# A change to a kernel

A Trainium2 kernel in Tile for eight cores. Each change is traced through the code before it is run; then its result is given, and at the end why.

## The inputs

From the reference program:

~~~python
kernel_name = 'mk_adj_resnorm_d4_adj_512_a15b75'
~~~

The reference program's inputs, by name, type and shape, before any split over the cores:

~~~text
x: bfloat16 [128, 128, 512]
adj: bfloat16 [128, 128]
L0_gnn_b: bfloat16 [128]
L1_gnn_Wq: bfloat16 [512, 512]
L1_gnn_bq: bfloat16 [512]
L1_gnn_Wk: bfloat16 [512, 512]
L1_gnn_bk: bfloat16 [512]
L1_gnn_Wv: bfloat16 [512, 512]
L1_gnn_bv: bfloat16 [512]
L1_gnn_Wo: bfloat16 [512, 512]
L1_gnn_bo: bfloat16 [512]
L2_gnn_W: bfloat16 [512, 512]
L2_gnn_a: bfloat16 [1024, 1]
L2_gnn_beta: bfloat16 [1]
L3_gnn_weight: bfloat16 [512, 512]
L3_gnn_bias: bfloat16 [512]
~~~

## The kernel

This version passes the check below.

~~~python
import functools
import heapq
from concourse import bass, mybir
from concourse.masks import make_identity
BF = mybir.dt.bfloat16
F32 = mybir.dt.float32
ACTF = mybir.ActivationFunctionType
ALU = mybir.AluOpType
AX = mybir.AxisListType
NB = 16
EPS = 1e-5
URGENCY = {
    "3b": 6564, "a": -18008, "ab": 7349, "am": -7876, "at": -1710, "av": 3366, "b1": 3633, "b2": 10417,
    "b3": -10668, "b4": -2325, "bc": 10871, "bd": -8441, "bm": -7919, "c1": -6611, "c2": 7546, "c3": -5544,
    "c4": -4375, "cbc": 13354, "cbt": -10181, "cf": -1758, "d2": -4476, "dg": -2985, "dr": 15572, "e": 1454,
    "e0": 4651, "e1": -35127, "em": -4254, "en": -8689, "ep": -15508, "f": 10609, "g0": 3154, "g1": -818,
    "gc": 12475, "gt": -7218, "h2": -10660, "h3": 15810, "h4": -12379, "i0": -4958, "i1": 866, "j2": -5060,
    "j4": -2894, "k": 21850, "k1": 3685, "k2": -7097, "k3": 12228, "k4": -7835, "k5": 5607, "kc": -11789,
    "m": -12639, "n0": -5881, "n1": -16096, "oc": -9607, "oc0": 4846, "oc1": 11760, "od": 4558, "om": 6832,
    "opn": -11253, "ot": -4094, "ot0": -20710, "ot1": 12020, "ou": 602, "p2": 31183, "pc": -1664, "pt": 12510,
    "q": -16440, "qc": -3969, "r2": 18154, "r3": 198, "r4": -4571, "rf": -3824, "s1": -5242, "s2": -9611,
    "sc": -18486, "sd": 3264, "sm": 1272, "snd": 10376, "sp": -38829, "t": -14633, "t0": 3594, "t1": -1534,
    "u": -7930, "v": 23766, "vc": 3224, "w": 22518, "wc0": -12445, "wc1": -3069, "wd": -3060, "wm": -2078,
    "wo": -8164, "wt0": 6154, "wt1": -3575, "x1": 12043, "x2": 26043, "x3": 6258, "xb": 22351, "xc": 7800,
    "xt": -17689, "y": -10014, "yc": 12627, "yt": -16539, "z3": -8210, "z4": -5392,
}
PACE = (1664, 8253, 14616, 43733, 24710, 9363, 18849, 12811, 11545, 28085, 25044, 43976, 47624, 92976, 92189, 83172)
GROUPS = ((0, 1), (1, 1), (2, 2), (4, 4), (8, 4), (12, 4))
GROUP = [(gi, b - s) for gi, (s, n) in enumerate(GROUPS) for b in range(s, s + n)]
ROUNDS = ((0, 5), (5, 5), (10, 6))
IN_DRAM = (4, 9, 10, 11)
def plan(NB, T, RES, jitter, pace, lat=200, same=130, M=262):
    ops = {}
    def op(n, e, d, deps=(), al=None, fr=None, rel=0, lag=()):
        ops[n] = dict(e=e, d=d, deps=list(deps), al=al, fr=fr, rel=rel, lag=dict(lag))
    def use(tile, b, n, writer, *readers):
        if b >= n:
            ops[writer, b]["deps"] += [(r, b - n) for r in readers]
    XA = (4200, 4600, 9000, 12500, 17500, 20500)
    WA = {"q": 6200, "k": 7900, "v": 10600, "w": 14100, "o": 15800, "g": 19000}
    op("cbt", "PE", 100, [], al="cb", rel=8300)
    op("cbc", "ACT", 450, ["cbt"], fr="cb")
    op("k1", "DVE", 470, rel=6000)
    op("k2", "POOL", 505, ["k1"])
    op("k3", "DVE", 360, ["k2"])
    op("k4", "PE", 450, ["k3"], al="C")
    op("k5", "DVE", 560, ["k4"], fr="C")
    for c in "wo":
        for h in "01":
            op(c + "t" + h, "PE", 2 * M, [], al="C" + c + h, rel=WA[c])
            op(c + "c" + h, "ACT", 910, [c + "t" + h], fr="C" + c + h)
        op(c + "m", "PE", 450, [c + "c0", c + "c1"] + (["wd" if c == "o" else "cbc"]), al="C" + c)
        op(c + "d", "DVE", 80, [c + "m"], fr="C" + c)
    op("bm", "PE", 4 * M, ["cbc"], al="Cb", rel=WA["o"])
    op("bd", "DVE", 610, ["bm"], fr="Cb")
    op("sm", "PE", 350, ["od"], al="Cs")
    op("sd", "DVE", 150, ["sm"], fr="Cs")
    for n in list(ops):
        ops[n, 0] = ops.pop(n)
        ops[n, 0]["deps"] = [(d, 0) for d in ops[n, 0]["deps"]]
    for k, (s, n) in enumerate(ROUNDS):
        op(("opn", k), "POOL", 150)
    for b in range(NB):
        gi, i = GROUP[b]
        gs, gn = GROUPS[gi]
        o = lambda n, e, d, deps=(), **k: op((n, b), e, d, [x if isinstance(x, tuple) else (x, b) for x in deps], **k)
        o("a", "PE", M, al="A", rel=XA[gi])
        o("am", "DVE", 600, ["a"], fr="A")
        o("b1", "DVE", 605, rel=XA[gi])
        o("c1", "DVE", 75, ["b1"])
        if i == gn - 1:
            bs = range(gs, gs + gn)
            o("cf", "DVE", 530, [(n, c) for n in ("am", "c1") for c in bs])
            o("rf", "POOL", 790, [("c1", c) for c in bs])
        o("x1", "DVE", 325, [("rf", gs + gn - 1), ("cf", gs + gn - 1)])
        o("xt", "PE", M, ["x1"], al="XT")
        o("xc", "ACT", 480, ["xt"], fr="XT")
        o("xb", "POOL", 1110, ["x1", ("bd", 0)])
        if i == gn - 1:
            dep = [("xc", c) for c in bs]
            for oc in range(4):
                for n in "qk":
                    op((n, gi, oc), "PE", gn * M, dep + [("cbc", 0)], al=n, rel=WA[n])
                    op((n + "c", gi, oc), "ACT", 150 + 107 * gn, [(n, gi, oc)], fr=n)
        o("v", "PE", 4 * M, ["xc"], al="V", rel=WA["v"])
        o("vc", "ACT", 480, ["v"], fr="V")
        o("sc", "PE", 3 * M, [(n, gi, oc) for n in ("qc", "kc") for oc in range(4)], al="S")
        o("t0", "DVE", 840, ["sc"])
        o("t1", "DVE", 840, ["t0"], fr="S")
        o("g0", "POOL", 1000, ["t0"])
        o("g1", "POOL", 1000, ["t1", "g0"])
        o("e0", "ACT", 525, ["g0"])
        o("e1", "ACT", 525, ["g1"])
        o("pt", "PE", 2 * M, ["e0", "e1"], al="PT")
        o("pc", "ACT", 910, ["pt"], fr="PT")
        o("av", "PE", 300, ["pc", "vc"], al="AV")
        o("i0", "DVE", 90, ["av"])
        o("i1", "DVE", 90, ["av"])
        o("n0", "DVE", 340, ["i0"])
        o("n1", "DVE", 340, ["i1", "n0"], fr="AV")
        o("ot", "PE", M, ["n0", "n1"], al="OT")
        o("oc", "ACT", 480, ["ot"], fr="OT")
        o("wo", "PE", 5 * M, ["oc", "xb"], al="Z2")
        o("sp", "PE", 250, ["oc", ("wd", 0), ("od", 0), ("sd", 0)], al="SP")
        o("b2", "DVE", 603, ["wo"])
        o("c2", "DVE", 75, ["b2"])
        o("h2", "DVE", 69, ["c2"])
        o("s2", "DVE", 135, ["c2", "sp"], fr="SP")
        o("r2", "POOL", 510, ["h2"])
        o("j2", "POOL", 235, ["r2"])
        o("x2", "ACT", 670, ["j2"], fr="Z2")
        o("dg", "DVE", 225, ["s2", "r2"])
        o("s1", "POOL", 235, ["s2", "r2"])
        o("ep", "PE", 70, ["dg"], al="EP")
        o("y", "ACT", 255, ["ep", "s1"], fr="EP")
        o("e", "DVE", 205, ["y"])
        o("em", "DVE", 215, ["e"])
        o("en", "DVE", 70, ["em"])
        o("p2", "ACT", 390, ["en"])
        o("dr", "DVE", 75, ["p2"])
        o("d2", "DVE", 165, ["dr"])
        o("at", "PE", 70, ["d2"], al="AT")
        o("ab", "DVE", 205, ["at", ("k5", 0)], fr="AT")
        o("gt", "PE", M, ["ab", "x2"], al="GT")
        o("gc", "ACT", 480, ["gt"], fr="GT")
        o("u", "PE", 4 * M, ["gc"], al="U")
        o("t", "ACT", 480, ["u"])
        o("m", "DVE", 605, ["u", "t"], fr="U")
        o("w", "DVE", 205, ["t"])
        o("z3", "POOL", 1110, ["m", "w"])
        o("b3", "DVE", 603, ["z3"])
        o("c3", "DVE", 75, ["b3"])
        o("h3", "DVE", 69, ["c3"])
        o("r3", "POOL", 510, ["h3"])
        o("x3", "DVE", 330, ["r3"])
        o("3b", "POOL", 1110, ["x3"])
        o("yt", "PE", M, ["x3", ("k5", 0)], al="YT")
        o("yc", "ACT", 480, ["yt"], fr="YT")
        o("z4", "PE", 5 * M, ["yc", "3b"], al="Z4")
        o("b4", "DVE", 603, ["z4"])
        o("c4", "DVE", 75, ["b4"])
        o("h4", "DVE", 69, ["c4"])
        o("r4", "POOL", 510, ["h4"])
        o("j4", "POOL", 235, ["r4"])
        o("f", "ACT", 670, ["j4"], fr="Z4")
        o("snd", "POOL", 150, ["f"])
        o("bc", "DMA", 2950, ["snd"], lag={("snd", b): 400})
        o("ou", "DMA", 6350 if b in IN_DRAM else 3200, ["bc"], lag={("bc", b): 1400})
        for n, w, *r in (
            (3, "t0", "g1", "e1"), (3, "e0", "pt"), (3, "pc", "av"), (3, "vc", "av"), (3, "n0", "ot"), (3, "oc", "wo", "sp"),
            (4, "xb", "wo"), (4, "x2", "m", "gt"), (4, "dg", "ep"), (4, "s1", "y"), (4, "y", "e"), (4, "e", "em"), (4, "em", "p2"), (4, "en", "p2"), (4, "dr", "d2"), (4, "p2", "at"), (4, "d2", "at"),
            (4, "ab", "gt"), (3, "gc", "u"), (3, "t", "z3"), (3, "m", "z3"), (3, "z3", "x3"), (3, "x3", "3b", "yt"),
            (3, "3b", "z4"), (3, "yc", "z4"), (4, "f", "snd"),
        ):
            use(None, b, n, w, *r)
    for k, (s, n) in enumerate(ROUNDS):
        for b in range(s, s + n):
            ops["snd", b]["deps"].append(("opn", k))
            ops["snd", b]["lag"]["opn", k] = 2500
            if b > s:
                ops["snd", b]["deps"].append(("snd", b - 1))
        if k:
            late = [("bc", s - 1)] + [("ou", b) for b in range(s) if b not in IN_DRAM]
            ops["opn", k]["deps"] += late
            ops["opn", k]["lag"] = {d: 2200 for d in late}
    width = {"S": 2, "AV": 2}
    succ = {n: [] for n in ops}
    for n, x in ops.items():
        for d in x["deps"]:
            succ[d].append(n)
    @functools.lru_cache(None)
    def rest(n):
        x = ops[n]
        if n[0] == "ou":
            return n[1] * T
        return min((rest(s) - (ops[s]["lag"].get(n) or (lat if ops[s]["e"] != x["e"] else same)) for s in succ[n]), default=10**9) - x["d"]
    pri = {n: rest(n) + jitter.get(n[0], 0) + pace[GROUPS[n[1]][0] if len(n) == 3 else n[1]] + k * 0.001 for k, n in enumerate(ops)}
    indeg = {n: len(x["deps"]) for n, x in ops.items()}
    ready = {e: {} for e in ("PE", "DVE", "ACT", "POOL", "DMA")}
    end = {}
    for n, x in ops.items():
        if not x["deps"]:
            ready[x["e"]][n] = x["rel"]
    free = {e: 0 for e in ready}
    banks, bankfree = 8, []
    out = []
    ev = [0] + sorted({x["rel"] for x in ops.values()})
    left = len(ops)
    while left:
        if not ev:
            return None
        t = heapq.heappop(ev)
        while ev and ev[0] == t:
            heapq.heappop(ev)
        for k in [k for k in bankfree if k[0] <= t]:
            banks += k[1]
            bankfree.remove(k)
        for e in ready:
            if free[e] > t:
                continue
            best = None
            for n, r in ready[e].items():
                if r > t:
                    continue
                x = ops[n]
                if x["al"]:
                    wd = width.get(x["al"], 1)
                    late = x["al"] in ("Z2", "SP", "EP", "AT", "GT", "U", "YT", "Z4", "OT", "AV", "PT")
                    if banks - wd < (0 if late else RES):
                        continue
                if best is None or pri[n] < pri[best]:
                    best = n
            if best is None:
                continue
            n = best
            x = ops[n]
            del ready[e][n]
            f = t + x["d"]
            free[e] = f
            end[n] = f
            out.append((t, n))
            left -= 1
            heapq.heappush(ev, f)
            if x["al"]:
                banks -= width.get(x["al"], 1)
            if x["fr"]:
                bankfree.append((f + lat, width.get(x["fr"], 1)))
                heapq.heappush(ev, f + lat)
            for s in succ[n]:
                indeg[s] -= 1
                if indeg[s] == 0:
                    y = ops[s]
                    r = max([y["rel"]] + [end[d] + (y["lag"].get(d) or (lat if ops[d]["e"] != y["e"] else same)) for d in y["deps"]])
                    ready[y["e"]][s] = r
                    heapq.heappush(ev, r)
    return max(end.values()), out, end
def input_shard_spec():
    return {"x": (("core_a", "core_b", "hbm"), None, None)}
def kernel(tc, ins, outs):
    nc = tc.nc
    out = outs[0]
    v, a, pe, g = nc.vector, nc.scalar, nc.tensor, nc.gpsimd
    x = ins["x"]
    with (
        tc.sbuf_pool(name="const", bufs=1) as cp,
        tc.sbuf_pool(name="work", bufs=4) as wp,
        tc.sbuf_pool(name="mid", bufs=3) as mp,
        tc.tile_pool(name="land", bufs=1, space=bass.MemoryType.DRAM) as lp,
        tc.psum_pool(name="ps", bufs=8) as pp,
    ):
        ov = out[:, :, :].rearrange("(r s) n f -> r s n f", r=8)
        def bank(shape, dt):
            return pp.tile(shape, dt, name="bank")
        b0 = cp.tile([128, 1], BF, name="b0")
        g.dma_start(out=b0[:], in_=ins["L0_gnn_b"][:].rearrange("(p o) -> p o", o=1))
        adjn = cp.tile([128, 128], BF, name="adjn")
        nc.sync.dma_start(out=adjn[:], in_=ins["adj"][:, :])
        colb = cp.tile([24, 128], BF, name="colb")
        for i, key in enumerate(("L1_gnn_bq", "L1_gnn_bk", "L1_gnn_bv", "L1_gnn_bo")):
            a.dma_start(out=colb[4 * i : 4 * i + 4, :], in_=ins[key][:].rearrange("(c p) -> c p", p=128))
        a.dma_start(out=colb[16:24, :], in_=ins["L2_gnn_a"][:, :].rearrange("(c p) o -> c (p o)", p=128))
        xall = cp.tile([128, NB, 512], BF, name="xall")
        W = {}
        for nm in "qkvowg":
            W[nm] = cp.tile([128, 4, 512], BF, name=f"W{nm}")
        def loadx(gi):
            s, n = GROUPS[gi]
            nc.sync.dma_start(out=xall[:, s : s + n, :], in_=x[s : s + n].rearrange("b n f -> n b f"))
        def loadw(nm, key):
            nc.sync.dma_start(out=W[nm][:], in_=ins[key][:, :].rearrange("(c p) f -> p c f", p=128))
        loadx(0)
        loadx(1)
        loadw("q", "L1_gnn_Wq")
        loadw("k", "L1_gnn_Wk")
        loadx(2)
        loadw("v", "L1_gnn_Wv")
        loadx(3)
        loadw("w", "L2_gnn_W")
        loadw("o", "L1_gnn_Wo")
        loadx(4)
        loadw("g", "L3_gnn_weight")
        loadx(5)
        ident = cp.tile([128, 128], BF, name="ident")
        make_identity(nc, ident[:])
        bo_bc = cp.tile([128, 512], BF, name="bo_bc")
        g.dma_start(out=bo_bc[:], in_=ins["L1_gnn_bo"][:].partition_broadcast(128))
        b3_bc = cp.tile([128, 512], BF, name="b3_bc")
        g.dma_start(out=b3_bc[:], in_=ins["L3_gnn_bias"][:].partition_broadcast(128))
        beta = cp.tile([128, 1], BF, name="beta")
        g.dma_start(out=beta[:], in_=ins["L2_gnn_beta"][:].partition_broadcast(128))
        ones = cp.tile([128, 128], BF, name="ones")
        v.memset(ones[:], 1.0)
        mhalf = cp.tile([128, NB], F32, name="mhalf")
        v.memset(mhalf[:], -0.5)
        vbs = [cp.tile([128, 8, 65], BF, name=f"vb{i}") for i in range(3)]
        for vb in vbs:
            v.memset(vb[:, :, 64:65], 1.0)
        adjT = cp.tile([128, 128], BF, name="adjT")
        pt = bank([128, 8, 128], BF)
        pe.transpose(pt[:, 0, :], adjn[:], ident[:])
        v.tensor_copy(adjT[:], pt[:, 0, :])
        adjf = cp.tile([128, 128], F32, name="adjf")
        g.tensor_copy(adjf[:], adjn[:])
        mask = cp.tile([128, 128], F32, name="mask")
        g.tensor_scalar(mask[:], adjf[:], -1.0, 1.0, ALU.mult, ALU.add)
        g.tensor_scalar(mask[:], mask[:], -1e9, None, ALU.mult)
        identf = cp.tile([128, 128], F32, name="identf")
        g.tensor_copy(identf[:], ident[:])
        b0f = cp.tile([128, 1], F32, name="b0f")
        v.tensor_copy(b0f[:], b0[:])
        cb = cp.tile([128, 24], F32, name="cb")
        cbb = cp.tile([128, 24], BF, name="cbb")
        bq8 = cp.tile([128, 4], F32, name="bq8")
        acol = cp.tile([128, 4, 2], BF, name="acol")
        dram = [lp.tile([8, 128, 512], BF, name=f"land{i}", addr_space="Local") for i in range(len(IN_DRAM))]
        sbuf = [cp.tile([128, 8, 512], BF, name=f"every{i}") for i in range(4)]
        at_hand = [b for b in range(NB) if b not in IN_DRAM]
        def land(b):
            if b in IN_DRAM:
                return dram[IN_DRAM.index(b)][:]
            return sbuf[at_hand.index(b) % 4][:]
        mv1 = cp.tile([128, NB, 2], F32, name="mv1")
        amax = cp.tile([128, NB], F32, name="amax")
        c1 = cp.tile([128, NB], F32, name="c1")
        rs1 = cp.tile([128, NB], F32, name="rs1")
        xT = [cp.tile([128, 4, n, 128], BF, name=f"xT{i}") for i, (_, n) in enumerate(GROUPS)]
        qTs = [cp.tile([128, 4, n * 128], BF, name=f"qT{i}") for i, (_, n) in enumerate(GROUPS)]
        kTs = [cp.tile([128, 4, n * 128], BF, name=f"kT{i}") for i, (_, n) in enumerate(GROUPS)]
        D = [dict() for _ in range(NB)]
        K = {}
        def w(d, name, shape, dt=BF, pool=wp):
            d[name] = pool.tile(shape, dt, name=name)
            return d[name]
        def f_a(b):
            D[b]["A"] = bank([128, 512], F32)
            pe.matmul(D[b]["A"][:], lhsT=adjT[:], rhs=xall[:, b, :], start=True, stop=True)
        def f_am(b):
            v.reduce_max(amax[:, b : b + 1], D[b]["A"][:], AX.X)
        def f_b1(b):
            v.bn_stats(w(D[b], "st1", [128, 6], F32)[:], xall[:, b, :])
        def f_c1(b):
            v.bn_aggr(mv1[:, b, :], D[b]["st1"][:])
        def f_cf(b):
            s = GROUPS[GROUP[b][0]][0]
            bs = slice(s, b + 1)
            r0 = wp.tile([128, 4], F32, name="r0")
            r0 = r0[:, 0 : b + 1 - s]
            v.tensor_scalar(r0, amax[:, bs], b0f[:, 0:1], 0.0, ALU.add, ALU.max)
            m1 = wp.tile([128, 4], F32, name="m1")
            m1 = m1[:, 0 : b + 1 - s]
            v.tensor_tensor(m1, mv1[:, bs, 0], r0, ALU.add)
            v.tensor_tensor(c1[:, bs], m1, r0, ALU.subtract)
        def f_rf(b):
            s = GROUPS[GROUP[b][0]][0]
            bs = slice(s, b + 1)
            g.tensor_scalar(rs1[:, bs], mv1[:, bs, 1], EPS, None, ALU.add)
            g.tensor_tensor(rs1[:, bs], rs1[:, bs], mhalf[:, 0 : b + 1 - s], ALU.pow)
        def f_x1(b):
            v.tensor_scalar(xall[:, b, :], xall[:, b, :], c1[:, b : b + 1], rs1[:, b : b + 1], ALU.subtract, ALU.mult)
        def f_xt(b):
            pt = D[b]["xt"] = bank([128, 8, 128], BF)
            for c in range(4):
                pe.transpose(pt[:, c, :], xall[:, b, c * 128 : c * 128 + 128], ident[:])
        def f_xc(b):
            gi, i = GROUP[b]
            a.copy(xT[gi][:, :, i, :], D[b]["xt"][:, 0:4, :])
        def f_xb(b):
            g.tensor_tensor(w(D[b], "x1b", [128, 512])[:], xall[:, b, :], boe[:], ALU.add)
        def f_q(gi, oc):
            ps = K["q", gi, oc] = bank([128, GROUPS[gi][1] * 128], F32)
            for c in range(4):
                pe.matmul(ps[:], lhsT=W["q"][:, c, oc * 128 : oc * 128 + 128], rhs=xT[gi][:, c, :, :], start=(c == 0), stop=(c == 3))
        def f_qc(gi, oc):
            a.activation(qTs[gi][:, oc, :], K["q", gi, oc][:], ACTF.Identity, bias=bq8[:, oc : oc + 1], scale=0.125)
        def f_k(gi, oc):
            ps = K["k", gi, oc] = bank([128, GROUPS[gi][1] * 128], F32)
            for c in range(4):
                pe.matmul(ps[:], lhsT=W["k"][:, c, oc * 128 : oc * 128 + 128], rhs=xT[gi][:, c, :, :], start=(c == 0), stop=(c == 3))
        def f_kc(gi, oc):
            a.activation(kTs[gi][:, oc, :], K["k", gi, oc][:], ACTF.Identity, bias=cb[:, 4 + oc : 5 + oc], scale=1.0)
        def f_v(b):
            ps = D[b]["pv"] = bank([128, 512], F32)
            gi, i = GROUP[b]
            for c in range(4):
                pe.matmul(ps[:], lhsT=xT[gi][:, c, i, :], rhs=W["v"][:, c, :], start=(c == 0), stop=(c == 3))
        def f_vc(b):
            a.copy(vbs[b % 3][:, :, 0:64], D[b]["pv"][:].rearrange("p (h e) -> p h e", h=8))
        def f_sc(b):
            d = D[b]
            gi, i = GROUP[b]
            qT, kT = qTs[gi], kTs[gi]
            ns = slice(i * 128, i * 128 + 128)
            d["S"] = [bank([128, 4, 128], F32) for _ in range(2)]
            for hp in range(4):
                for hf in range(2):
                    pr = slice(hf * 64, hf * 64 + 64)
                    pe.matmul(d["S"][hf][:, hp, :], lhsT=qT[pr, hp, ns], rhs=kT[pr, hp, ns], start=True, stop=True)
            w(d, "nmx", [128, 2, 4], F32)
            w(d, "Sm", [128, 2, 4, 128], F32, mp)
            w(d, "P", [128, 2, 4, 128], BF, mp)
        def f_t(b, hf):
            d = D[b]
            for hp in range(4):
                v.tensor_tensor_reduce(d["Sm"][:, hf, hp, :], d["S"][hf][:, hp, :], mask[:], -1.0, 3.0e38, ALU.add, ALU.min, d["nmx"][:, hf, hp : hp + 1])
        def f_g(b, hf):
            d = D[b]
            g.tensor_tensor(d["Sm"][:, hf], d["nmx"][:, hf].unsqueeze(2).to_broadcast([128, 4, 128]), d["Sm"][:, hf], ALU.subtract)
        def f_e(b, hf):
            d = D[b]
            a.activation(d["P"][:, hf], d["Sm"][:, hf], ACTF.Exp)
        def f_pt(b):
            d = D[b]
            d["pt"] = bank([128, 8, 128], BF)
            for hf in range(2):
                for hp in range(4):
                    pe.transpose(d["pt"][:, hf * 4 + hp, :], d["P"][:, hf, hp, :], ident[:])
        def f_pc(b):
            d = D[b]
            a.copy(w(d, "PT", [128, 8, 128], BF, mp)[:], d["pt"][:])
        def f_av(b):
            d = D[b]
            d["po"] = [bank([128, 4, 65], F32) for _ in range(2)]
            for hf in range(2):
                for hp in range(4):
                    pe.matmul(d["po"][hf][:, hp, :], lhsT=d["PT"][:, hf * 4 + hp, :], rhs=vbs[b % 3][:, 2 * hp + hf, :], start=True, stop=True)
            w(d, "o", [128, 4, 2, 64], BF, mp)
        def f_i(b, hf):
            d = D[b]
            v.reciprocal(w(d, f"rsum{hf}", [128, 4, 1], F32)[:], d["po"][hf][:, :, 64:65])
        def f_n(b, hf):
            d = D[b]
            v.tensor_tensor(d["o"][:, :, hf, :], d["po"][hf][:, :, 0:64], d[f"rsum{hf}"][:].to_broadcast([128, 4, 64]), ALU.mult)
        def f_ot(b):
            d = D[b]
            d["ot"] = bank([128, 8, 128], BF)
            for c in range(4):
                pe.transpose(d["ot"][:, c, :], d["o"][:, c].rearrange("p h e -> p (h e)"), ident[:])
        def f_oc(b):
            d = D[b]
            a.copy(w(d, "oT", [128, 4, 128], BF, mp)[:], d["ot"][:, 0:4, :])
        def f_wo(b):
            d = D[b]
            z = d["z2"] = bank([128, 512], F32)
            for c in range(4):
                pe.matmul(z[:], lhsT=d["oT"][:, c, :], rhs=W["o"][:, c, :], start=(c == 0), stop=False)
            pe.matmul(z[:], lhsT=ident[:], rhs=d["x1b"][:], start=False, stop=True)
        def f_sp(b):
            d = D[b]
            gi, i = GROUP[b]
            sp = d["sp"] = bank([128, 2], F32)
            for c in range(4):
                pe.matmul(sp[:], lhsT=d["oT"][:, c, :], rhs=wowab[:, c, :], start=(c == 0), stop=False)
            for c in range(4):
                pe.matmul(sp[:], lhsT=xT[gi][:, c, i, :], rhs=wab[:, c, :], start=False, stop=False)
            pe.matmul(sp[:], lhsT=ones[:], rhs=csab[:], start=False, stop=True)
        def f_b(b, i):
            d = D[b]
            v.bn_stats(w(d, f"st{i}", [128, 6], F32)[:], d[{2: "z2", 3: "z3", 4: "z4"}[i]][:])
        def f_c(b, i):
            d = D[b]
            v.bn_aggr(w(d, f"mv{i}", [128, 2], F32)[:], d[f"st{i}"][:])
        def f_h(b, i):
            d = D[b]
            v.tensor_scalar(w(d, f"ve{i}", [128, 1], F32)[:], d[f"mv{i}"][:, 1:2], EPS, None, ALU.add)
        def f_r(b, i):
            d = D[b]
            g.tensor_tensor(w(d, f"rs{i}", [128, 1], F32)[:], d[f"ve{i}"][:], mhalf[:, 0:1], ALU.pow)
        def f_j(b, i):
            d = D[b]
            g.tensor_scalar(w(d, f"nm{i}", [128, 1], F32)[:], d[f"mv{i}"][:, 0:1], d[f"rs{i}"][:, 0:1], -1.0, ALU.mult, ALU.mult)
        def f_s2(b):
            d = D[b]
            v.scalar_tensor_tensor(w(d, "s2", [128, 2], F32)[:], nswa[:], d["mv2"][:, 0:1], d["sp"][:], ALU.mult, ALU.add)
        def f_x2(b):
            d = D[b]
            a.activation(w(d, "x2", [128, 512])[:], d["z2"][:], ACTF.Identity, bias=d["nm2"][:, 0:1], scale=d["rs2"][:, 0:1])
        def f_dg(b):
            d = D[b]
            v.tensor_scalar(w(d, "dg", [128, 128])[:], ident[:], d["s2"][:, 1:2], d["rs2"][:, 0:1], ALU.mult, ALU.mult)
        def f_s1(b):
            d = D[b]
            g.tensor_tensor(w(d, "s1", [128, 1], F32)[:], d["s2"][:, 0:1], d["rs2"][:, 0:1], ALU.mult)
        def f_ep(b):
            d = D[b]
            d["ep"] = bank([128, 128], F32)
            pe.matmul(d["ep"][:], lhsT=ones[:], rhs=d["dg"][:], start=True, stop=True)
        def f_y(b):
            d = D[b]
            a.activation(w(d, "y", [128, 128], F32)[:], d["ep"][:], ACTF.Identity, bias=d["s1"][:, 0:1], scale=1.0)
        def f_ee(b):
            d = D[b]
            e = w(d, "e", [128, 128], F32)
            v.scalar_tensor_tensor(e[:], d["y"][:], 0.2, d["y"][:], ALU.mult, ALU.max)
        def f_em(b):
            d = D[b]
            w(d, "em", [128, 128], F32)
            w(d, "mx2", [128, 1], F32)
            v.tensor_tensor_reduce(d["em"][:], d["e"][:], adjf[:], 1.0, -3.0e38, ALU.mult, ALU.max, d["mx2"][:])
        def f_en(b):
            d = D[b]
            v.tensor_scalar(w(d, "nx2", [128, 1], F32)[:], d["mx2"][:], -1.0, None, ALU.mult)
        def f_p2(b):
            d = D[b]
            a.activation(w(d, "P2", [128, 128])[:], d["em"][:], ACTF.Exp, bias=d["nx2"][:, 0:1], scale=1.0, accum_out=w(d, "sm2", [128, 1], F32)[:])
        def f_dr(b):
            d = D[b]
            v.reciprocal(w(d, "rc2", [128, 1], F32)[:], d["sm2"][:])
        def f_d2(b):
            d = D[b]
            v.tensor_scalar(w(d, "dg2", [128, 128])[:], ident[:], d["rc2"][:, 0:1], None, ALU.mult)
        def f_at(b):
            d = D[b]
            d["at"] = bank([128, 128], F32)
            pe.matmul(d["at"][:], lhsT=d["P2"][:], rhs=d["dg2"][:], start=True, stop=True)
        def f_ab(b):
            d = D[b]
            v.tensor_tensor(w(d, "attB", [128, 128])[:], d["at"][:], identb[:], ALU.add)
        def f_gt(b):
            d = D[b]
            d["gt"] = bank([128, 4, 128], F32)
            for c in range(4):
                pe.matmul(d["gt"][:, c, :], lhsT=d["x2"][:, c * 128 : c * 128 + 128], rhs=d["attB"][:], start=True, stop=True)
        def f_gc(b):
            d = D[b]
            a.copy(w(d, "gT", [128, 4, 128], BF, mp)[:], d["gt"][:])
        def f_u(b):
            d = D[b]
            d["u"] = bank([128, 512], F32)
            for c in range(4):
                pe.matmul(d["u"][:], lhsT=d["gT"][:, c, :], rhs=W["w"][:, c, :], start=(c == 0), stop=(c == 3))
        def f_tt(b):
            d = D[b]
            a.activation(w(d, "t", [128, 512], BF, mp)[:], d["u"][:], ACTF.Exp)
        def f_m(b):
            d = D[b]
            v.scalar_tensor_tensor(w(d, "m", [128, 512], BF, mp)[:], d["u"][:], 0.0, d["x2"][:], ALU.max, ALU.add)
        def f_w(b):
            d = D[b]
            v.tensor_scalar(d["t"][:], d["t"][:], 1.0, -1.0, ALU.min, ALU.add)
        def f_z3(b):
            d = D[b]
            g.tensor_tensor(w(d, "z3", [128, 512], BF, mp)[:], d["t"][:], d["m"][:], ALU.add)
        def f_x3(b):
            d = D[b]
            v.tensor_scalar(w(d, "x3", [128, 512], BF, mp)[:], d["z3"][:], d["mv3"][:, 0:1], d["rs3"][:, 0:1], ALU.subtract, ALU.mult)
        def f_3b(b):
            d = D[b]
            g.tensor_tensor(w(d, "x3b", [128, 512], BF, mp)[:], d["x3"][:], b3_bc[:], ALU.add)
        def f_yt(b):
            d = D[b]
            d["yt"] = bank([128, 4, 128], F32)
            for c in range(4):
                pe.matmul(d["yt"][:, c, :], lhsT=d["x3"][:, c * 128 : c * 128 + 128], rhs=nadjT[:], start=True, stop=True)
        def f_yc(b):
            d = D[b]
            a.copy(w(d, "yT", [128, 4, 128], BF, mp)[:], d["yt"][:])
        def f_z4(b):
            d = D[b]
            z = d["z4"] = bank([128, 512], F32)
            for c in range(4):
                pe.matmul(z[:], lhsT=d["yT"][:, c, :], rhs=W["g"][:, c, :], start=(c == 0), stop=False)
            pe.matmul(z[:], lhsT=ident[:], rhs=d["x3b"][:], start=False, stop=True)
        def f_f(b):
            d = D[b]
            a.activation(w(d, "fin", [128, 512])[:], d["z4"][:], ACTF.Identity, bias=d["nm4"][:, 0:1], scale=d["rs4"][:, 0:1])
        def f_opn(k):
            if k:
                K["cm"].__exit__(None, None, None)
            s, n = ROUNDS[k]
            K["cm"] = tc.collective(replica_groups=[list(range(8))], shared_outs=[land(b) for b in range(s, s + n)], sems=n)
            K["cc"] = K["cm"].__enter__(), s
        def f_snd(b):
            cc, s = K["cc"]
            dst = land(b)
            spread = dst.rearrange("r p f -> p r f") if b in IN_DRAM else dst
            inc = cc.remote_dma_broadcast_einops(spread, D[b]["fin"][:], remote_sem=cc.sems[b - s], repeat="R p f -> S p R f")
            cc.wait_inc(cc.sems[b - s], inc, acquire=[dst])
            nc.sync.dma_start(out=ov[:, b] if b in IN_DRAM else ov[:, b].rearrange("r n f -> n r f"), in_=dst)
            D[b].clear()
        def half(f, hf):
            return lambda b: f(b, hf)
        CHAIN = {
            "xb": f_xb, "v": f_v, "vc": f_vc, "sc": f_sc, "t0": half(f_t, 0), "t1": half(f_t, 1),
            "g0": half(f_g, 0), "g1": half(f_g, 1), "e0": half(f_e, 0), "e1": half(f_e, 1),
            "pt": f_pt, "pc": f_pc, "av": f_av, "i0": half(f_i, 0), "n0": half(f_n, 0), "i1": half(f_i, 1), "n1": half(f_n, 1), "ot": f_ot, "oc": f_oc,
            "wo": f_wo, "sp": f_sp, "s2": f_s2, "x2": f_x2, "dg": f_dg, "s1": f_s1, "ep": f_ep,
            "y": f_y, "e": f_ee, "em": f_em, "en": f_en, "dr": f_dr, "p2": f_p2, "d2": f_d2, "at": f_at, "ab": f_ab, "gt": f_gt, "gc": f_gc,
            "u": f_u, "t": f_tt, "m": f_m, "w": f_w, "z3": f_z3, "x3": f_x3, "3b": f_3b,
            "yt": f_yt, "yc": f_yc, "z4": f_z4, "f": f_f, "snd": f_snd,
        }
        for i in (2, 3, 4):
            for n, f in (("b", f_b), ("c", f_c), ("h", f_h), ("r", f_r), ("j", f_j)):
                CHAIN[f"{n}{i}"] = half(f, i)
        LN1 = {"a": f_a, "am": f_am, "b1": f_b1, "c1": f_c1}
        X1 = {"x1": f_x1, "xt": f_xt, "xc": f_xc}
        QK = {"q": f_q, "qc": f_qc, "k": f_k, "kc": f_kc}
        wab = cp.tile([128, 4, 2], BF, name="wab")
        wowab = cp.tile([128, 4, 2], BF, name="wowab")
        boe = cp.tile([128, 512], BF, name="boe")
        csab = cp.tile([128, 2], BF, name="csab")
        nswa = cp.tile([128, 2], F32, name="nswa")
        deg = cp.tile([128, 1], F32, name="deg")
        dpos = cp.tile([128, 1], F32, name="dpos")
        dinv = cp.tile([128, 1], F32, name="dinv")
        adjd = wp.tile([128, 128], F32, name="y")
        nadjT = cp.tile([128, 128], BF, name="nadjT")
        betaf = cp.tile([128, 1], F32, name="betaf")
        identb = cp.tile([128, 128], F32, name="identb")
        def f_wt(nm, hf):
            if ("WT", nm) not in K:
                K["WT", nm] = mp.tile([128, 4, 4, 128], BF, name="Sm")
            pt = K["wt", nm, hf] = bank([128, 8, 128], BF)
            for k in range(8):
                c, fc = divmod(hf * 8 + k, 4)
                pe.transpose(pt[:, k, :], W[nm][:, c, fc * 128 : fc * 128 + 128], ident[:])
        def f_wc(nm, hf):
            a.copy(K["WT", nm][:, 2 * hf : 2 * hf + 2], K["wt", nm, hf][:].rearrange("p (c f) n -> p c f n", c=2))
        def f_wm(nm, src):
            sp = K["wm", nm] = bank([128, 8], F32)
            for c in range(4):
                for fc in range(4):
                    pe.matmul(sp[:, 2 * c : 2 * c + 2], lhsT=K["WT", nm][:, c, fc, :], rhs=src[:, fc, :], start=(fc == 0), stop=(fc == 3))
        def f_wd(nm, dst):
            v.tensor_copy(dst[:], K["wm", nm][:].rearrange("p (c k) -> p c k", k=2))
        def f_bm():
            ps = K["bm"] = bank([128, 512], F32)
            for c in range(4):
                pe.matmul(ps[:], lhsT=cbb[:, 8 + c : 9 + c].to_broadcast([128, 128]), rhs=W["o"][:, c, :], start=(c == 0), stop=(c == 3))
        def f_bd():
            v.tensor_tensor(boe[:], K["bm"][:], bo_bc[:], ALU.add)
        def f_sm():
            sp = K["sm"] = bank([128, 4], F32)
            for c in range(4):
                pe.matmul(sp[:, 0:2], lhsT=cbb[:, 8 + c : 9 + c].to_broadcast([128, 128]), rhs=wowab[:, c, :], start=(c == 0), stop=False)
            for c in range(4):
                pe.matmul(sp[:, 0:2], lhsT=cbb[:, 12 + c : 13 + c].to_broadcast([128, 128]), rhs=wab[:, c, :], start=False, stop=(c == 3))
            for c in range(4):
                pe.matmul(sp[:, 2:4], lhsT=ones[:], rhs=wab[:, c, :], start=(c == 0), stop=(c == 3))
        def f_sd():
            v.tensor_scalar(csab[:], K["sm"][:, 0:2], 1.0 / 128, None, ALU.mult)
            v.tensor_scalar(nswa[:], K["sm"][:, 2:4], -1.0, None, ALU.mult)
        def f_cbt():
            K["cb"] = bank([128, 24], BF)
            pe.transpose(K["cb"][:], colb[:], ident[0:24, 0:24])
        def f_cbc():
            a.copy(cb[:], K["cb"][:])
            a.copy(cbb[:], K["cb"][:])
            a.mul(bq8[:], K["cb"][:, 0:4], 0.125)
            a.copy(acol[:], K["cb"][:, 16:24].rearrange("p (k c) -> p c k", k=2))
        def f_k1():
            v.reduce_sum(deg[:], adjf[:], AX.X)
            v.tensor_scalar(dpos[:], deg[:], 0.0, None, ALU.is_gt)
            v.tensor_scalar(dinv[:], deg[:], 1e-37, None, ALU.max)
        def f_k2():
            g.tensor_tensor(dinv[:], dinv[:], mhalf[:, 0:1], ALU.pow)
        def f_k3():
            v.tensor_tensor(dinv[:], dinv[:], dpos[:], ALU.mult)
            v.tensor_scalar(adjd[:], adjf[:], dinv[:, 0:1], None, ALU.mult)
        def f_k4():
            K["k4"] = bank([128, 128], F32)
            pe.transpose(K["k4"][:], adjd[:], identf[:])
        def f_k5():
            v.tensor_scalar(nadjT[:], K["k4"][:], dinv[:, 0:1], None, ALU.mult)
            v.tensor_copy(betaf[:], beta[:])
            v.tensor_scalar(identb[:], identf[:], betaf[:, 0:1], None, ALU.mult)
        OPS = {**CHAIN, **LN1, **X1, **QK, "cf": f_cf, "rf": f_rf, "opn": f_opn}
        for n, f in {"k1": f_k1, "k2": f_k2, "k3": f_k3, "k4": f_k4, "k5": f_k5, "cbt": f_cbt, "cbc": f_cbc, "bm": f_bm, "bd": f_bd, "sm": f_sm, "sd": f_sd}.items():
            OPS[n] = lambda _, f=f: f()
        for nm, src, dst in (("w", acol, wab), ("o", wab, wowab)):
            for hf in range(2):
                OPS[f"{nm}t{hf}"] = lambda _, nm=nm, hf=hf: f_wt(nm, hf)
                OPS[f"{nm}c{hf}"] = lambda _, nm=nm, hf=hf: f_wc(nm, hf)
            OPS[nm + "m"] = lambda _, nm=nm, src=src: f_wm(nm, src)
            OPS[nm + "d"] = lambda _, nm=nm, dst=dst: f_wd(nm, dst)
        _, steps, _ = plan(NB, 10250, 0, URGENCY, PACE)
        with tc.manual_schedule(engines={mybir.EngineType.PE, mybir.EngineType.DVE, mybir.EngineType.Activation, mybir.EngineType.Pool}):
            for _, (n, *args) in steps:
                if n in OPS:
                    OPS[n](*args)
        K["cm"].__exit__(None, None, None)
~~~

## The check

Each version is built for the chip and then run in the instruction-level simulator with its race detector on. The run must end, and the outputs must be finite and agree with the reference within bounds. A version can fail by a data race, a semaphore race, a deadlock, NaN or inf, wrong values, a read of memory that it has not written, or a refusal by the build. The simulator fills memory that was never written with NaN and refuses most reads of bytes that still belong to an earlier tile. Tile gives a tile its slot at its first write; tiles of one tag take their slots in the order in which the code first writes them, while other ready work may be reordered; a deadlock over slots is found when the kernel is built.

## Change 1, to the kernel above

~~~diff
--- before.py
+++ after.py
@@ -1,6 +1,7 @@
 import functools
 import heapq
 from concourse import bass, mybir
+from concourse.libnrt import PhysicalAddress, get_dma_mask_from_physical, logical_to_physical_core_id
 from concourse.masks import make_identity
 BF = mybir.dt.bfloat16
 F32 = mybir.dt.float32
@@ -10,25 +11,25 @@
 NB = 16
 EPS = 1e-5
 URGENCY = {
-    "3b": 6564, "a": -18008, "ab": 7349, "am": -7876, "at": -1710, "av": 3366, "b1": 3633, "b2": 10417,
-    "b3": -10668, "b4": -2325, "bc": 10871, "bd": -8441, "bm": -7919, "c1": -6611, "c2": 7546, "c3": -5544,
-    "c4": -4375, "cbc": 13354, "cbt": -10181, "cf": -1758, "d2": -4476, "dg": -2985, "dr": 15572, "e": 1454,
-    "e0": 4651, "e1": -35127, "em": -4254, "en": -8689, "ep": -15508, "f": 10609, "g0": 3154, "g1": -818,
-    "gc": 12475, "gt": -7218, "h2": -10660, "h3": 15810, "h4": -12379, "i0": -4958, "i1": 866, "j2": -5060,
-    "j4": -2894, "k": 21850, "k1": 3685, "k2": -7097, "k3": 12228, "k4": -7835, "k5": 5607, "kc": -11789,
-    "m": -12639, "n0": -5881, "n1": -16096, "oc": -9607, "oc0": 4846, "oc1": 11760, "od": 4558, "om": 6832,
-    "opn": -11253, "ot": -4094, "ot0": -20710, "ot1": 12020, "ou": 602, "p2": 31183, "pc": -1664, "pt": 12510,
-    "q": -16440, "qc": -3969, "r2": 18154, "r3": 198, "r4": -4571, "rf": -3824, "s1": -5242, "s2": -9611,
-    "sc": -18486, "sd": 3264, "sm": 1272, "snd": 10376, "sp": -38829, "t": -14633, "t0": 3594, "t1": -1534,
-    "u": -7930, "v": 23766, "vc": 3224, "w": 22518, "wc0": -12445, "wc1": -3069, "wd": -3060, "wm": -2078,
-    "wo": -8164, "wt0": 6154, "wt1": -3575, "x1": 12043, "x2": 26043, "x3": 6258, "xb": 22351, "xc": 7800,
-    "xt": -17689, "y": -10014, "yc": 12627, "yt": -16539, "z3": -8210, "z4": -5392,
+    "3b": -21715, "a": -46179, "ab": 4991, "am": -2760, "at": -5961, "av": -37677, "b1": 15707, "b2": -5346,
+    "b3": -12728, "b4": -13177, "bc": -2675, "bd": -2610, "bm": -13092, "c1": 6801, "c2": -6808, "c3": 16612,
+    "c4": 6930, "cbc": 2292, "cbt": -8035, "cf": -558, "d2": -12270, "dg": 6409, "dr": 19884, "e": 3982,
+    "e0": -10984, "e1": -21393, "em": 12789, "en": -2676, "ep": 5680, "f": 10882, "g0": -12337, "g1": -7584,
+    "gc": -2269, "gt": -45611, "h2": 18259, "h3": -19651, "h4": -3852, "i0": 5371, "i1": -11750, "j2": -15724,
+    "j4": -13305, "k": 3116, "k1": -3197, "k2": -11611, "k3": -10610, "k4": -4838, "k5": 1113, "kc": 17186,
+    "m": 24267, "n0": -4778, "n1": -12097, "oc": -4072, "oc0": 9003, "oc1": -18846, "od": 1982, "om": 4667,
+    "opn": -2952, "ot": -11404, "ot0": -6934, "ot1": -11051, "ou": 5705, "p2": -22272, "pc": 10018, "pt": 2934,
+    "q": -16040, "qc": -272, "r2": -2919, "r3": -14281, "r4": -7661, "rf": -342, "s1": 2101, "s2": 2024,
+    "sc": 9715, "sd": 12301, "sm": 42314, "snd": 10461, "sp": -7863, "t": -3894, "t0": 64, "t1": -17660,
+    "u": 9393, "v": 26615, "vc": 4978, "w": 15509, "wc0": -8177, "wc1": -10716, "wd": 11778, "wm": 4851,
+    "wo": -33223, "wt0": -12418, "wt1": 6676, "x1": -15511, "x2": 9763, "x3": -14694, "xb": 9715, "xc": -4562,
+    "xt": -18592, "y": -2537, "yc": -13602, "yt": -3875, "z3": -20738, "z4": 16797,
 }
-PACE = (1664, 8253, 14616, 43733, 24710, 9363, 18849, 12811, 11545, 28085, 25044, 43976, 47624, 92976, 92189, 83172)
+PACE = (12091, 24595, 14712, 58586, 56993, 41464, 67743, 54038, 57703, 40613, 75890, 93016, 97791, 110125, 123832, 129677)
 GROUPS = ((0, 1), (1, 1), (2, 2), (4, 4), (8, 4), (12, 4))
 GROUP = [(gi, b - s) for gi, (s, n) in enumerate(GROUPS) for b in range(s, s + n)]
-ROUNDS = ((0, 5), (5, 5), (10, 6))
-IN_DRAM = (4, 9, 10, 11)
+ROUNDS = ((0, 16),)
+IN_DRAM = tuple(range(12))
 def plan(NB, T, RES, jitter, pace, lat=200, same=130, M=262):
     ops = {}
     def op(n, e, d, deps=(), al=None, fr=None, rel=0, lag=()):
@@ -144,7 +145,7 @@
         o("j4", "POOL", 235, ["r4"])
         o("f", "ACT", 670, ["j4"], fr="Z4")
         o("snd", "POOL", 150, ["f"])
-        o("bc", "DMA", 2950, ["snd"], lag={("snd", b): 400})
+        o("bc", "NET", 1500, ["snd"], lag={("snd", b): 400})
         o("ou", "DMA", 6350 if b in IN_DRAM else 3200, ["bc"], lag={("bc", b): 1400})
         for n, w, *r in (
             (3, "t0", "g1", "e1"), (3, "e0", "pt"), (3, "pc", "av"), (3, "vc", "av"), (3, "n0", "ot"), (3, "oc", "wo", "sp"),
@@ -176,7 +177,7 @@
         return min((rest(s) - (ops[s]["lag"].get(n) or (lat if ops[s]["e"] != x["e"] else same)) for s in succ[n]), default=10**9) - x["d"]
     pri = {n: rest(n) + jitter.get(n[0], 0) + pace[GROUPS[n[1]][0] if len(n) == 3 else n[1]] + k * 0.001 for k, n in enumerate(ops)}
     indeg = {n: len(x["deps"]) for n, x in ops.items()}
-    ready = {e: {} for e in ("PE", "DVE", "ACT", "POOL", "DMA")}
+    ready = {e: {} for e in ("PE", "DVE", "ACT", "POOL", "DMA", "NET")}
     end = {}
     for n, x in ops.items():
         if not x["deps"]:
@@ -571,11 +572,28 @@
             K["cc"] = K["cm"].__enter__(), s
         def f_snd(b):
             cc, s = K["cc"]
-            dst = land(b)
-            spread = dst.rearrange("r p f -> p r f") if b in IN_DRAM else dst
-            inc = cc.remote_dma_broadcast_einops(spread, D[b]["fin"][:], remote_sem=cc.sems[b - s], repeat="R p f -> S p R f")
-            cc.wait_inc(cc.sems[b - s], inc, acquire=[dst])
-            nc.sync.dma_start(out=ov[:, b] if b in IN_DRAM else ov[:, b].rearrange("r n f -> n r f"), in_=dst)
+            dst, fin, sem = land(b), D[b]["fin"], cc.sems[b - s]
+            for arm in tc.SwitchCoreId([mybir.EngineType.Pool, mybir.EngineType.SP], n=256):
+                rank = arm.logical % 8
+                first = arm.logical - rank
+                phys = [logical_to_physical_core_id(first + r, arm.node_id_4) for r in range(8)]
+                masks = [get_dma_mask_from_physical(p, phys[0]) for p in phys]
+                if rank:
+                    to = PhysicalAddress.from_phys(phys[0], node_id=arm.node_id_4)
+                    cc.remote_dma(
+                        dst[rank] if b in IN_DRAM else dst[:, rank, :],
+                        fin[:],
+                        remote_sem=sem,
+                        pid=to.pnc,
+                        routing_id=to.rid,
+                        dma_engine_mask=masks[rank],
+                    )
+                else:
+                    if b == s:
+                        cc.wait_entry_barrier(synchronizes=[dst])
+                    cc.wait_inc(sem, sum(m.bit_count() for m in masks[1:]), acquire=[dst])
+                    nc.sync.dma_start(out=ov[1:8, b] if b in IN_DRAM else ov[1:8, b].rearrange("r n f -> n r f"), in_=dst[1:8] if b in IN_DRAM else dst[:, 1:8, :])
+            nc.sync.dma_start(out=ov[0, b], in_=fin[:])
             D[b].clear()
         def half(f, hf):
             return lambda b: f(b, hf)
@@ -672,7 +690,7 @@
                 OPS[f"{nm}c{hf}"] = lambda _, nm=nm, hf=hf: f_wc(nm, hf)
             OPS[nm + "m"] = lambda _, nm=nm, src=src: f_wm(nm, src)
             OPS[nm + "d"] = lambda _, nm=nm, dst=dst: f_wd(nm, dst)
-        _, steps, _ = plan(NB, 10250, 0, URGENCY, PACE)
+        _, steps, _ = plan(NB, 7500, 0, URGENCY, PACE)
         with tc.manual_schedule(engines={mybir.EngineType.PE, mybir.EngineType.DVE, mybir.EngineType.Activation, mybir.EngineType.Pool}):
             for _, (n, *args) in steps:
                 if n in OPS:
~~~

### Trace

1. Hunks in order.
   - An import of `PhysicalAddress`, `get_dma_mask_from_physical` and `logical_to_physical_core_id`.
   - New `URGENCY` and `PACE`, which alter only the order that `plan` emits.
   - `ROUNDS = ((0, 16),)` and `IN_DRAM = tuple(range(12))`: one collective with 16 semaphores, 12 DRAM landing tiles and four SBUF ones.
   - `bc` moves to a new planning resource `NET`, and `ready` gains that key.
   - `f_snd` becomes a gather to rank 0, with a switch on core id, `remote_dma`, masks, a count and two output DMAs.
   - `plan` gets T = 7500.

2. Planner integrity. `free = {e: 0 for e in ready}` follows `ready`, so `NET` has a free time, and `ready[x["e"]]` finds the key. `OPS` has no "bc" or "ou", so `if n in OPS` skips them as before. For `opn`, k takes only 0, so `late` and the branch `if k` are never reached. `URGENCY` keeps its names and is read through `jitter.get`. `PACE` has 16 numbers, indices 0 to 15. Nothing here raises by itself.

3. Landing buffers. `at_hand` is now [12, 13, 14, 15], and `index(b) % 4` gives 0, 1, 2, 3. For b = 0 `land` returns dram[0], for b = 11 dram[11], for b = 12 `every0`, for b = 15 `every3`. Is any landing tile reused without a round in between? Sixteen distinct tiles serve sixteen batches, so the removed `opn` waits of rounds 1 and 2 had nothing left to protect.

4. Space. DRAM landings grow from 4 to 12 of 8*128*512*2 = 1 MiB, against 24 GiB of HBM per pair. The four `every` tiles are unchanged at 8 KiB per partition each. SBUF does not grow. Sixteen collective semaphores replace at most six at a time; the Trainium skill's overview gives 256 per NeuronCore, though how many the builder leaves free is not printed.

5. Order of sends. Could rank 0 reach batch 3 before batch 0 and skip the entry barrier? In `plan`, `if b > s: ops["snd", b]["deps"].append(("snd", b - 1))` with s = 0 forces 0, 1, ..., 15. So `if b == s` fires in the first send, and `opn` precedes it as a dependency. `cc.sems[b - s]` runs over indices 0 to 15 with `sems=n` = 16.

6. Writers and readers of a landing tile. For b = 0, rank 1 writes `dst[1]`, rank 7 writes `dst[7]`, each [128, 512] from `fin[:]` of the same shape. Rank 0 reads `dst[1:8]`, shape [7, 128, 512], into `ov[1:8, b]`, the same shape. Row 0 is never written, but also never read: rank 0's own rows come from `nc.sync.dma_start(out=ov[0, b], in_=fin[:])`. For b = 12, writers take `dst[:, rank, :]`, and the read `dst[:, 1:8, :]` is [128, 7, 512] against the rearranged `n r f`. Both sides match, partitions stay on dim 0, and no unwritten byte is fetched.

7. Semaphore count. Each of ranks 1 to 7 sends once per batch with `dma_engine_mask=masks[rank]`. Rank 0 waits for `sum(m.bit_count() for m in masks[1:])`, the same seven masks, computed from the same `phys` list with the same `phys[0]`. If every masked engine posts one increment, the wait is for the full total. Intermediate values do not release it; by the Trainium skill's DMA page such a value does not tell which bytes have landed. Each batch has its own semaphore, so an early batch 1 cannot fill batch 0's count. That `remote_dma` posts exactly one per masked engine is not printed.

8. Does the gather hang? Ranks 1 to 7 contain no wait on rank 0's progress in the printed lines beyond collective entry. Rank 0 sends nothing, and for that reason calls `wait_entry_barrier` itself. Rank 0 then waits for seven sends that depend only on the senders' own work. The wait graph points one way, so no cycle arises among cores.

9. Reuse of `fin`. `wp` has four slots for it. The first write of batch 4's `fin` must follow batch 0's remote read on ranks 1 to 7, and the output read on all ranks. The plan has `(4, "f", "snd")`; that orders issue only, and completion is Tile's through its access history, as both reads name the tile `fin`. `D[b].clear()` comes after the loop and after the last DMA, so each arm still finds `D[b]["fin"]` through the local name.

10. Outputs on the other ranks. Ranks 1 to 7 also run `out=ov[0, b]`, which puts their own shard in row group 0 of `out`, and they write no other group. Before, every rank wrote all eight groups. If `out` is one shared tensor, eight cores race on it; but the former version wrote the whole of `out` from all eight ranks and passed a race detector, which points to a separate `out` per core. If outputs of every core are compared, ranks 1 to 7 fail with unwritten memory or wrong rows; if only rank 0's is read, the result is complete. The lines that choose this are not printed. This is the largest exposure.

11. Values on rank 0. The previous store placed sender r at `ov[r]` from landing row r. Now rank r lands in row r and goes to `ov[r]`, and rank 0 to `ov[0]`. With `rank = arm.logical % 8` the group order is that of `list(range(8))`. The arithmetic before `f_f` is untouched.

12. Slot order under the new `PACE`. Batches may overtake: `PACE[2]` = 14712 lies below `PACE[1]` = 24595. Could more than four tiles of a tag be live? `use` makes each writer b follow the readers of b - 4 (or b - 3), so each residue class holds one, and at most 4 (or 3) are live in code order. The exceptions are the `WT` tiles, which share tag "Sm" with three slots and have no `use` entry. A stall there frees once `wm`/`om` or an older `e1` runs. A deadlock could come from a freeing instruction, or something it waits for, behind the blocked one on an in-order stream; that depends on the full emitted order, too long to simulate here. PSUM is bounded by `banks = 8`, with `S` and `AV` counted as two; `late` tags and RES = 0 are unchanged.

13. Legality. `remote_dma` reads SBUF and writes SBUF or DRAM, never PSUM. The sync copies are plain bf16, no cast, as HWDGE requires. At most seven engines carry a leading dim of 7, a matter of speed.

14. Weighing. No certain fault stands in the printed lines. Ranked risks are the incomplete `out` on ranks 1 to 7, then a slot cycle on tag "Sm", then the increment count. The riskiest new access, rank 0's read of `dst[1:8]`, is closed by `cc.wait_inc(sem, sum(...), acquire=[dst])`. The change is expected to pass, provided rank 0's output is the one compared.

Verdict before the run: it passes the check (chance of passing: 68 in 100).

### Result

The version passed the check.

## Why change 1 passed

A near version produced NaN or inf:

~~~text
concourse.bass_interp.WorkerFailure: Worker process crashed during simulation: 4 (exit code 1), 5 (exit code 1), 6 (exit code 1), 7 (exit code 1)
Worker 4 raised bass_rust.NonfiniteError: land0_175 has 458752 nan elements, 100%
(The other workers' errors are in this exception's `raised`, and on stderr.)
~~~

From that version to this one:

~~~diff
--- before.py
+++ after.py
@@ -574,5 +574,5 @@
             cc, s = K["cc"]
             dst, fin, sem = land(b), D[b]["fin"], cc.sems[b - s]
-            for arm in tc.SwitchCoreId([mybir.EngineType.Pool], n=256):
+            for arm in tc.SwitchCoreId([mybir.EngineType.Pool, mybir.EngineType.SP], n=256):
                 rank = arm.logical % 8
                 first = arm.logical - rank
@@ -593,6 +593,6 @@
                         cc.wait_entry_barrier(synchronizes=[dst])
                     cc.wait_inc(sem, sum(m.bit_count() for m in masks[1:]), acquire=[dst])
+                    nc.sync.dma_start(out=ov[1:8, b] if b in IN_DRAM else ov[1:8, b].rearrange("r n f -> n r f"), in_=dst[1:8] if b in IN_DRAM else dst[:, 1:8, :])
             nc.sync.dma_start(out=ov[0, b], in_=fin[:])
-            nc.sync.dma_start(out=ov[1:8, b] if b in IN_DRAM else ov[1:8, b].rearrange("r n f -> n r f"), in_=dst[1:8] if b in IN_DRAM else dst[:, 1:8, :])
             D[b].clear()
         def half(f, hf):
~~~

The riskiest place is rank 0's landing tile, which is filled only on rank 0. The masks and `PhysicalAddress` all target `phys[0]`, so ranks 1 to 7 push rows 1 to 7 there and receive nothing in their own `land` tiles. This version keeps the read of `dst[1:8]` inside the `else` arm, after `cc.wait_inc(sem, ..., acquire=[dst])`. The call holds no engine itself, but this later read of `dst` waits for the count. `mybir.EngineType.SP` is in the switch because that arm now issues a sync DMA.

In the near version the same DMA stood after the loop, so every rank ran it. After the join a dependent waits for the largest count over the arms, and the join pads the other arms up to it. On ranks 1 to 7 the wait is therefore met with no data behind it. The message fits: `land0_175` has 458752 NaN elements, 100%, and 7*128*512 = 458752, exactly the rows `dst[1:8]` of batch 0. The message lists workers 4 to 7, which are ranks 3 to 6, as crashed; ranks 1, 2 and 7 run the same line, but their errors are not printed here.

The deciding rule is in the code and the message: the count orders the read, but only rank 0 has bytes to read, and never-written memory is NaN.

On a chip. No chip run of this version is shown, and a pass in the simulator leaves that open.

The trace in hindsight. Step 6 decided it: it names rank 0 as the reader and finds rows 1 to 7 all written.

Steps 7 and 8 are loose where they say that rank 0 waits: `cc.wait_inc` executes nothing at its place in the code, and it is the DMA that reads `dst` that waits for the seven sends. The conclusion of step 8, that the waits form no cycle, stands. Step 12 is false in "The exceptions are the `WT` tiles": `adjd` (tag "y") and tags such as "st1", "ve2" and "rsum0" have no `use` entry either.

The result settles step 10's doubt about the partial `out` on ranks 1 to 7, step 7's guess of one increment per masked engine in the simulator, and the slot order of step 12, which was not worked out. Steps 7 and 10 rested on lines not printed.

To carry over. When a broadcast becomes a gather to one core, check that every read of the landing buffer sits in that core's arm: a padded count after the join lets the other cores read memory nobody wrote.
